# A change to a kernel

A Trainium2 kernel in raw Bass. Each change is traced through the code before it is run; then its result is given, and at the end why.

## The inputs

From the reference program:

~~~python
kernel_name = 'mk_metaformer_d1_conv_nhwc512_r4_4f874f'
~~~

The reference program's inputs, by name, type and shape:

~~~text
x: float32 [8, 16, 16, 128]
L0_conv_w_qkv: float32 [128, 384]
L0_conv_q_gamma: float32 [16]
L0_conv_q_beta: float32 [16]
L0_conv_k_gamma: float32 [16]
L0_conv_k_beta: float32 [16]
L0_ffn_gate_w: float32 [8, 128]
L0_ffn_gate_b: float32 [8]
L0_ffn_w1: float32 [8, 128, 512]
L0_ffn_b1: float32 [8, 512]
L0_ffn_w2: float32 [8, 512, 128]
L0_ffn_b2: float32 [8, 128]
~~~

## The kernel

This version passes the check below. Parts that the changes do not touch are left out, as marked.

~~~python
from contextlib import ExitStack
import numpy as np
import concourse.bass as bass
from concourse import mybir
F32 = mybir.dt.float32
F16 = mybir.dt.float16
BF16 = mybir.dt.bfloat16
I32 = mybir.dt.int32
U16 = mybir.dt.uint16
U32 = mybir.dt.uint32
ALU = mybir.AluOpType
ACT = mybir.ActivationFunctionType
AX = mybir.AxisListType.X
P = 128
HEADS, DH = 8, 16
TOPK = 2
CAP_FACTOR = 1.2
LN_C_EPS, LN_H_EPS, LN_T_EPS = 1e-6, 1e-5, 1e-5
UPPER_DIGITS = (4, 4, 3, 3)
LOWER_DIGITS = (3, 3, 3, 3, 4)
def build(nc, x, w_qkv, q_gamma, q_beta, k_gamma, k_beta, gate_w, gate_b, w1, b1, w2, b2, out):
    B, L, W, C = x.shape
    N = L * W
    T = B * N
    E, _, HID = w1.shape
    NT = T // P
    TPB = N // P
    HC = HID // P
    CAP = int(CAP_FACTOR * T / E)
    CHUNKS = [(c * P, min(P, CAP - c * P)) for c in range(-(-CAP // P))]
    NC = len(CHUNKS)
    LAST, HALF = NC - 1, P // 2
    assert CHUNKS[LAST][1] <= HALF and E % 2 == 0
    TE = NT * E
    ROW = C + 2 * E
    SPILL = (2 + E) * T
    MAJ = 32
    SUB = P // MAJ
    CM = NC * SUB
    GROUPS = ((0, 2), (2, 4), (4, 8))
    PER_PAIR = 2 * NC + 1
    ROUNDS = [(half, sum(ds[i + 1:]), d) for half, ds in enumerate((UPPER_DIGITS, LOWER_DIGITS)) for i, d in enumerate(ds)]
    NR = len(ROUNDS)
    CAND = 2 ** max(d for _, _, d in ROUNDS) - 1
    FAR = 4096.0
    CUTS = (0, 3 * NT // 8, 3 * NT // 4, NT)
    GATHERS_AFTER = (10, 3, 4, 3)
    QUARTERS = [(q * NT // 4, (q + 1) * NT // 4) for q in range(4)]
    X_PARTS = [(0, 1), (1, 2), (2, B // 2), (B // 2, B)]
    def part_of(b):
        return next(n for n, (_, end) in enumerate(X_PARTS) if b < end)
    assert C == P and TE == P and HEADS * DH == C
    x_d = x.rearrange("b l w c -> (b l w) c").rearrange("(t p) c -> p t c", p=P)
    out_rows = out.rearrange("b l w c -> (b l w) c")
    out_d = out_rows.rearrange("(t p) c -> p t c", p=P)
    table = nc.dram_tensor("table", [T, ROW], F32, kind="Internal").ap()
    table_d = table.rearrange("(t p) c -> p t c", p=P)
    parts = nc.dram_tensor("parts", [SPILL + (E // 2 + 1) * P, C], F32, kind="Internal").ap()
    parts_d = parts[0:2 * T, :].rearrange("(k t p) c -> p k t c", k=2, p=P)
    parts_flat = parts[0:2 * T, :].rearrange("(p t) c -> p (t c)", p=P)
    with ExitStack() as ctx:
        def sb(name, shape, dt=F32):
            return ctx.enter_context(nc.sbuf_tensor(name, shape, dt))
        def sem(name):
            return ctx.enter_context(nc.semaphore(name))
        x_sb = sb("x_sb", [P, NT, C])
        wqkv = sb("wqkv", [C, 3 * C])
        vecs = sb("vecs", [P, 4, DH])
        gate_rows = sb("gate_rows", [E, C])
        gate_bias = sb("gate_bias", [P, E])
        b1_rows = sb("b1_rows", [E * HC, P])
        b2_sb = sb("b2_sb", [P, E, C])
        w1_sb = sb("w1_sb", [C, E, HID])
        w2_sb = sb("w2_sb", [P, E, HC, C])
        ident = sb("ident", [P, P])
        ones = sb("ones", [P, P])
        head_mask = sb("head_mask", [P, P])
        sqrt_first = sb("sqrt_first", [P, 1])
        head_mean = sb("head_mean", [P, P])
        upto = sb("upto", [P, P], BF16)
# ... lines 81 to 86 left out
        third_up = sb("third_up", [P, E])
        zeros = sb("zeros", [P, 8 * C])
        token16 = sb("token16", [P, NT], F16)
        iota_maj = sb("iota_maj", [P, MAJ, NT], U16)
# ... lines 91 to 102 left out
        w_c = sb("w_c", [C, 3 * C])
        w_sum = sb("w_sum", [C, 2 * HEADS])
        q_rows = sb("q_rows", [1, 2, HEADS, DH])
        q_cols = sb("q_cols", [P, 2])
        kbeta_rows = sb("kbeta_rows", [P, HEADS, DH])
        stat = sb("stat", [P, NT, 6])
        mv = sb("mv", [P, NT, 2])
# ... lines 110 to 116 left out
        ksq = sb("ksq", [P, NT, C])
        kss = sb("kss", [P, NT, HEADS])
        kq_var = sb("kq_var", [P, NT, 2, HEADS])
        kq_std = sb("kq_std", [P, NT, 2, HEADS])
        kq_rstd = sb("kq_rstd", [P, NT, 2, HEADS])
        kn = ksq
        dots = sb("dots", [P, B, P])
        att = sb("att", [P, NT, C])
        xb = sb("xb", [P, NT, C])
        x1 = att
        stat2 = sb("stat2", [P, NT, 6])
        mv2 = sb("mv2", [P, NT, 2])
        std2 = sb("std2", [P, NT])
        rstd2 = sb("rstd2", [P, NT])
        rows = sb("rows", [P, NT, ROW])
        x1T = xT
        shift2 = sb("shift2", [P, NT])
        gate_c = sb("gate_c", [E, C])
        gate_sum = sb("gate_sum", [E, 1])
# ... lines 136 to 150 left out
        choice = sb("choice", [P, NT, E])
        rows_index = rows[:, :, C + E:ROW].bitcast(U32)
        upper = sb("upper", [P, NT, E], U16)
        lower = sb("lower", [P, NT, E], U16)
# ... lines 155 to 178 left out
        PAIR_ROWS = 2 * LAST + 1
# ... lines 180 to 188 left out
        TAILS = E // 2 + 1
# ... lines 190 to 192 left out
        banks = [ctx.enter_context(nc.psum_tensor(f"bank{i}", [P, 512], F32)) for i in range(8)]
        ps_T, ps_q, ps_kv, ps_d, ps_o, ps_T1, ps_qss, misc = banks
        ps_logit = misc[:, 0:TE]
        ps_small = misc[:, 256:512]
# ... lines 197 to 200 left out
        ps_grids = [banks[6], banks[4], banks[7]]
        ps_indexes = [banks[3], banks[5], banks[6]]
        ps_tails = [banks[0], banks[0], banks[4]]
        ps_cnt = banks[7]
        x_in = [sem(f"x_in{n}") for n in range(len(X_PARTS))]
        wqkv_in, vecs_in, gate_in, b_in, w1_in, w2_in = (sem(n) for n in (
            "wqkv_in", "vecs_in", "gate_in", "b_in", "w1_in", "w2_in"))
        pool_step, dve_step = sem("pool_step"), sem("dve_step")
        ident_ready, const_ready, warm_ready = sem("ident_ready"), sem("const_ready"), sem("warm_ready")
        wh_ready, wv_ready, wmean_done, wc_ready, vec_ready, gatec_ready = (
            sem("wh_ready"), sem("wv_ready"), sem("wmean_done"), sem("wc_ready"), sem("vec_ready"), sem("gatec_ready"))
        rows_ready = sem("rows_ready")
        cols_T, cols_ready, eps_ready = sem("cols_T"), sem("cols_ready"), sem("eps_ready")
        gate_T, b1T_done = sem("gate_T"), sem("b1T_done")
        var_ready, std_ready, rstd_ready = sem("var_ready"), sem("std_ready"), sem("rstd_ready")
        T_done, T_copied = sem("T_done"), sem("T_copied")
        q_done, q_copied, kv_done, kv_copied = sem("q_done"), sem("q_copied"), sem("kv_done"), sem("kv_copied")
        qss_done, kqvar_ready, kqstd_ready, kqrstd_ready, kn_ready = (
            sem("qss_done"), sem("kqvar_ready"), sem("kqstd_ready"), sem("kqrstd_ready"), sem("kn_ready"))
        d_done, dots_ready, o_done, o_used, x1_ready = (
            sem("d_done"), sem("dots_ready"), sem("o_done"), sem("o_used"), sem("x1_ready"))
        var2_ready, std2_ready, shift2_ready, x2_ready = (
            sem("var2_ready"), sem("std2_ready"), sem("shift2_ready"), sem("x2_ready"))
        T1_done, T1_copied, logit_done = sem("T1_done"), sem("T1_copied"), sem("logit_done")
        shifted_ready, exp_ready, routed_ready = sem("shifted_ready"), sem("exp_ready"), sem("routed_ready")
        compared, summed, member_ready, run_done = (
            sem("compared"), sem("summed"), sem("member_ready"), sem("run_done"))
        onehot_ready, grid_done, grid_ready, index_done, index_ready = (
            sem("onehot_ready"), sem("grid_done"), sem("grid_ready"), sem("index_done"), sem("index_ready"))
        pair_gathered = [sem(f"pair_gathered{g}") for g in range(E // 2)]
        gathered = [sem(f"gathered{e}") for e in range(E)]
        xgT_done, xgT_ready, h_done, h_ready, y_done, y_ready = (
            sem("xgT_done"), sem("xgT_ready"), sem("h_done"), sem("h_ready"), sem("y_done"), sem("y_ready"))
        table_out, cleared, chosen = sem("table_out"), sem("cleared"), sem("chosen")
        pool_started = sem("pool_started")
        zeros_ready, put_early, put_last = sem("zeros_ready"), sem("put_early"), sem("put_last")
        first_in = [sem(f"first_in{q}") for q in range(4)]
        second_in = [sem(f"second_in{q}") for q in range(4)]
        summed_out, out_done = sem("summed_out"), sem("out_done")
        block = ctx.enter_context(nc.Block())
        def img(b):
            return slice(b * TPB, (b + 1) * TPB)
        def cols(b):
            return slice(b * N, (b + 1) * N)
        def xg_chunk(e, c):
            if c < LAST:
                return xg[:, e // 2, e % 2 * LAST + c, :]
            at = e % 2 * HALF
            return xg[at:at + CHUNKS[LAST][1], e // 2, 2 * LAST, :]
        EARLY_PUTS = LAST * (E - 1) + E // 2
        def tail_of(e):
            return (E // 2, 0) if e == E - 1 else (e // 2, e % 2 * HALF)
        def group_of(e):
            return next((e0, e1) for e0, e1 in GROUPS if e0 <= e < e1)
        def index_at(e, c):
            e0, _ = group_of(e)
            return e0 // 2 * PER_PAIR + (e - e0) * NC + c
        def tail_index_at(e):
            e0, e1 = group_of(e)
            return e0 // 2 * PER_PAIR + (e1 - e0) * NC + (e - e0) // 2
        STEPS = B + 5
        def live(b):
            return 0 <= b < B
        @block.sync
        def _(sp):
            for n, (b0, b1_) in enumerate(X_PARTS):
                part = slice(b0 * TPB, b1_ * TPB)
                sp.dma_start(x_sb[:, part, :], x_d[:, part, :]).then_inc(x_in[n], 16)
                if n == 0:
                    sp.dma_start(wqkv[:, :], w_qkv).then_inc(wqkv_in, 16)
                if n == 1:
                    for k, v in enumerate((q_gamma, q_beta, k_gamma, k_beta)):
                        sp.dma_start(vecs[:, k, :], v.partition_broadcast(P)).then_inc(vecs_in, 16)
                    sp.dma_start(gate_rows[:, :], gate_w).then_inc(gate_in, 16)
            sp.dma_start(gate_bias[:, :], gate_b.partition_broadcast(P)).then_inc(gate_in, 16)
            sp.dma_start(b1_rows[:, :], b1.rearrange("e (c p) -> (e c) p", p=P)).then_inc(b_in, 16)
            sp.dma_start(w1_sb[:, :, :], w1.rearrange("e c h -> c e h")).then_inc(w1_in, 16)
            sp.dma_start(w2_sb[:, :, :, :].rearrange("p e c d -> p (e c) d"),
                         w2.rearrange("e (c p) d -> p (e c) d", p=P)).then_inc(w2_in, 16)
            sp.dma_start(b2_sb[:, :, :].rearrange("p e c -> p (e c)"),
                         b2.rearrange("e c -> (e c)").partition_broadcast(P)).then_inc(b_in, 16)
            sp.wait_ge(zeros_ready, 1)
            for n in range(4):
                sp.dma_start(parts_flat[:, n * 8 * C:(n + 1) * 8 * C], zeros[:, :]).then_inc(cleared, 16)
            sp.wait_ge(x2_ready, NT)
            sp.wait_ge(routed_ready, 2)
            sp.dma_start(table_d, rows[:, :, :]).then_inc(table_out, 16)
            sp.wait_ge(table_out, 16)
            sp.wait_ge(cleared, 64)
            sp.wait_ge(put_early, 16 * EARLY_PUTS)
            for q, (t0, t1) in enumerate(QUARTERS):
                sp.dma_start(first_part[:, t0:t1, :], parts_d[:, 0, t0:t1, :]).then_inc(first_in[q], 16)
            sp.wait_ge(put_last, 16 * NC)
            for q, (t0, t1) in enumerate(QUARTERS):
                sp.dma_start(second_part[:, t0:t1, :], parts_d[:, 1, t0:t1, :]).then_inc(second_in[q], 16)
            for q, (t0, t1) in enumerate(QUARTERS):
                sp.wait_ge(summed_out, q + 1)
                sp.dma_start(out_d[:, t0:t1, :], x1[:, t0:t1, :]).then_inc(out_done, 16)
            sp.wait_ge(out_done, 64)
        @block.gpsimd
        def _(pool):
            steps = [0]
            def link(ins):
                steps[0] += 1
                ins.then_inc(pool_step, 1)
                pool.wait_ge(pool_step, steps[0])
            pool.memset(eps[:, 0:1], LN_C_EPS)
            pool.memset(eps[:, 1:2], LN_H_EPS).then_inc(eps_ready, 1)
            pool.memset(warm_rhs[:, :], 0.0).then_inc(warm_ready, 1)
            link(pool.memset(ident[:, :], 0.0))
            pool.affine_select(out=ident[:, :], in_=ident[:, :], compare_op=ALU.not_equal, fill=1.0,
                               base=0, pattern=[[-1, P]], channel_multiplier=1).then_inc(ident_ready, 1)
            pool.memset(col_mean[:, :], 1.0 / C)
            link(pool.memset(ones[:, :], 1.0))
            hm = head_mask[:, :].rearrange("p (h d) -> p h d", d=DH)
            link(pool.affine_select(out=hm, in_=ones[:, :].rearrange("p (h d) -> p h d", d=DH),
                                    compare_op=ALU.is_ge, fill=0.0, base=0,
                                    pattern=[[-DH, HEADS], [0, DH]], channel_multiplier=1))
            link(pool.affine_select(out=hm, in_=hm, compare_op=ALU.is_ge, fill=0.0, base=DH - 1,
                                    pattern=[[DH, HEADS], [0, DH]], channel_multiplier=-1))
            pool.tensor_scalar(head_mean[:, :], head_mask[:, :], 1.0 / N, None, ALU.mult).then_inc(const_ready, 1)
            def late_constants():
# ... lines 323 to 333 left out
                pool.memset(expert_run[:, :], 1.0)
                pool.iota(digits[:, :, :], [[1, CAND], [0, E]], base=1, channel_multiplier=0, allow_small_or_imprecise_dtypes=True)
                pool.iota(token_id[:, :], [[P, NT]], base=0, channel_multiplier=1, allow_small_or_imprecise_dtypes=True)
                pool.iota(token16[:, :], [[P, NT]], base=0, channel_multiplier=1, allow_small_or_imprecise_dtypes=True)
                pool.iota(iota_maj[:, :, :], [[1, MAJ], [0, NT]], base=0, channel_multiplier=0, allow_small_or_imprecise_dtypes=True)
                pool.iota(iota_cm[:, :, :], [[1, CM], [0, NT]], base=0, channel_multiplier=0, allow_small_or_imprecise_dtypes=True)
                pool.memset(spread[:, :, :], 0.0)
                link(pool.affine_select(out=own_block[:, :], in_=ones[:, 0:P // MAJ], compare_op=ALU.is_ge, fill=0.0, base=0,
                                        pattern=[[-MAJ, P // MAJ]], channel_multiplier=1))
                pool.affine_select(out=own_block[:, :], in_=own_block[:, :], compare_op=ALU.is_ge, fill=0.0, base=MAJ - 1,
                                   pattern=[[MAJ, P // MAJ]], channel_multiplier=-1)
                link(pool.tensor_tensor(fold64[:, :], ident[:, 0:P // 2], ident[:, P // 2:P], ALU.add))
                link(pool.tensor_tensor(fold32[:, :], fold64[:, 0:MAJ], fold64[:, MAJ:2 * MAJ], ALU.add))
                pool.memset(tile_run[:, :, :, 0:1], 0.0)
                pool.memset(expert_run[:, :].rearrange("p (t e) -> p t e", e=E)[:, :, 0:1], 0.0)
                for b in range(SUB):
                    ins = pool.tensor_copy(spread[:, b, b * MAJ:(b + 1) * MAJ], fold32[:, :])
                ins.then_inc(const_ready, 1)
            def scale_k(b):
                def by_head(a):
                    return a.rearrange("p t (h d) -> p t h d", d=DH)
                pool.wait_ge(kv_copied, 4 * b + 2)
                pool.wait_ge(kqrstd_ready, b + 1)
                link(pool.tensor_tensor(by_head(kn[:, img(b), :]), by_head(kv[:, img(b), 0:C]),
                                        kq_rstd[:, img(b), 0, :].unsqueeze(3).broadcast_to([P, TPB, HEADS, DH]), ALU.mult))
                pool.tensor_tensor(by_head(kn[:, img(b), :]), by_head(kn[:, img(b), :]),
                                   vecs[:, 2, :].unsqueeze(1).unsqueeze(1).broadcast_to([P, TPB, HEADS, DH]),
                                   ALU.mult).then_inc(kn_ready, 1)
            def residual(b):
                pool.wait_ge(o_used, b + 1)
                pool.tensor_tensor(x1[:, img(b), :], att[:, img(b), :], xb[:, img(b), :], ALU.add).then_inc(x1_ready, 1)
            pool.memset(zeros[:, :], 0.0).then_inc(zeros_ready, 1)
            pool.memset(y_tail[:, :, :], 0.0)
            pool.iota(tail_rows[:, :], [[P, TAILS]], base=SPILL, channel_multiplier=1)
            pool.iota(third_up[:, :], [[T, E]], base=3 * T, channel_multiplier=0, allow_small_or_imprecise_dtypes=True)
            pool.iota(spill_id[:, :, :], [[P, NT], [T, E]], base=2 * T, channel_multiplier=1,
                      allow_small_or_imprecise_dtypes=True)
            pool.wait_ge(vecs_in, 64)
            pool.tensor_copy(kbeta_rows[:, :, :],
                             vecs[:, 3, :].unsqueeze(1).broadcast_to([P, HEADS, DH])).then_inc(vec_ready, 1)
            for s in range(STEPS):
                if live(s - 3):
                    residual(s - 3)
                if live(s - 1):
                    scale_k(s - 1)
            late_constants()
            def gather(e, c):
                pool.wait_ge(index_ready, 2 * GROUPS.index(group_of(e)) + (1 if c < LAST else 2))
                if c < LAST:
                    pool.indirect_dma_start(
                        out=xg_chunk(e, c), out_offset=None, in_=table,
                        in_offset=bass.IndirectOffsetOnAxis(ap=index[:, index_at(e, c):index_at(e, c) + 1], axis=0)).then_inc(gathered[e], 16)
                else:
                    pool.indirect_dma_start(
                        out=xg[:, e // 2, 2 * LAST, :], out_offset=None, in_=table,
                        in_offset=bass.IndirectOffsetOnAxis(ap=index[:, tail_index_at(e):tail_index_at(e) + 1], axis=0)
                    ).then_inc(pair_gathered[e // 2], 16)
            pool.wait_ge(chosen, 1)
            pool.tensor_copy(rows[:, :, C:C + E], g3[:, :, :]).then_inc(routed_ready, 1)
            link(pool.tensor_scalar(choice[:, :, :], choice[:, :, :], float(T), None, ALU.mult))
            link(pool.tensor_tensor(choice[:, :, :], choice[:, :, :],
                                    third_up[:, :].unsqueeze(1).broadcast_to([P, NT, E]), ALU.subtract))
            link(pool.tensor_tensor(choice[:, :, :], choice[:, :, :], g4[:, :, :], ALU.mult))
            link(pool.tensor_tensor(choice[:, :, :], choice[:, :, :], spill_id[:, :, :], ALU.add))
            pool.tensor_copy(rows_index, choice[:, :, :]).then_inc(routed_ready, 1)
            def put(e):
                done = put_last if e == E - 1 else put_early
                if e == 0:
                    pool.wait_ge(cleared, 64)
                for c in range(LAST):
                    at = e % 2 * LAST + c
                    pool.wait_ge(y_ready, NC * e + c + 1)
                    pool.indirect_dma_start(
                        out=parts, out_offset=bass.IndirectOffsetOnAxis(
                            ap=xg_rows[:, e // 2, at, C + E + e:C + E + e + 1], axis=0),
                        in_=y[:, e, c, :], in_offset=None).then_inc(done, 16)
                if e % 2 == 1 or e == E - 2:
                    tail, _ = tail_of(e)
                    n = HALF if e >= E - 2 else P
                    pool.wait_ge(y_ready, NC * (e + 1))
                    pool.indirect_dma_start(
                        out=parts, out_offset=bass.IndirectOffsetOnAxis(ap=tail_rows[0:n, tail:tail + 1], axis=0),
                        in_=y_tail[0:n, tail, :], in_offset=None).then_inc(done, 16)
# ... lines 417 to 434 left out
        def _(act):
            def copy_xT(b):
                act.wait_ge(T_done, b + 1)
                act.activation(xT[:, cols(b)], ps_T[:, 0:N], ACT.Copy).then_inc(T_copied, 1)
            def token_std(b):
                act.wait_ge(var_ready, b + 1)
                act.activation(std[:, img(b)], mv[:, img(b), 1], ACT.Sqrt, bias=eps[:, 0:1]).then_inc(std_ready, 1)
            act.wait_ge(eps_ready, 1)
            act.activation(sqrt_first[:, :], eps[:, 0:1], ACT.Sqrt)
            act.wait_ge(wqkv_in, 16)
            act.activation(w_h[:, 2 * C:3 * C], wqkv[:, 2 * C:3 * C], ACT.Copy).then_inc(wv_ready, 1)
            copy_xT(0)
            token_std(0)
            act.wait_ge(vecs_in, 64)
            act.activation(q_rows[:, :, :, :], vecs[0:1, 0:2, :].unsqueeze(2).broadcast_to([1, 2, HEADS, DH]),
                           ACT.Copy).then_inc(rows_ready, 1)
            act.wait_ge(cols_T, 1)
            act.activation(q_cols[:, :], ps_small[:, 0:2], ACT.Copy).then_inc(cols_ready, 1)
            act.wait_ge(cols_ready, 1)
            for s in range(STEPS):
                if live(s + 1):
                    copy_xT(s + 1)
                if live(s + 1):
                    token_std(s + 1)
                if live(s):
                    act.wait_ge(q_done, s + 1)
                    act.activation(qsqT[:, cols(s)], ps_q[:, 0:N], ACT.Square).then_inc(q_copied, 1)
                    act.activation(qT[:, cols(s)], ps_q[:, 0:N], ACT.Copy, scale=q_cols[:, 0:1]).then_inc(q_copied, 1)
                if live(s - 1):
                    act.wait_ge(kqvar_ready, s)
                    act.activation(kq_std[:, img(s - 1), :, :], kq_var[:, img(s - 1), :, :], ACT.Sqrt,
                                   bias=zero1[:, :]).then_inc(kqstd_ready, 1)
                if live(s):
                    src = ps_kv[:, :].rearrange("p (t c) -> p t c", t=TPB)
                    act.wait_ge(kv_done, s + 1)
                    act.activation(ksq[:, img(s), :], src[:, :, 0:C], ACT.Square).then_inc(kv_copied, 1)
                    act.activation(kv[:, img(s), 0:C], src[:, :, 0:C], ACT.Copy).then_inc(kv_copied, 1)
                    act.wait_ge(rstd_ready, s + 1)
                    for i in range(TPB):
                        t = s * TPB + i
                        act.activation(kv[:, t, C:2 * C], src[:, i, C:2 * C], ACT.Copy,
                                       scale=rstd[:, t:t + 1]).then_inc(kv_copied, 1)
                if live(s - 4):
                    act.wait_ge(T1_done, s - 3)
                    act.activation(x1T[:, cols(s - 4)], ps_T1[:, 0:N], ACT.Copy).then_inc(T1_copied, 1)
            act.wait_ge(var2_ready, 1)
            act.activation(std2[:, :], mv2[:, :, 1], ACT.Sqrt, bias=eps[:, 1:2]).then_inc(std2_ready, 1)
            act.wait_ge(shifted_ready, 1)
            act.activation(expd[:, :, :], shifted[:, :, :], ACT.Exp).then_inc(exp_ready, 1)
            act.wait_ge(shift2_ready, 1)
            for t in range(NT):
                act.activation(rows[:, t, 0:C], x1[:, t, :], ACT.Identity, bias=shift2[:, t:t + 1],
                               scale=rstd2[:, t:t + 1]).then_inc(x2_ready, 1)
            def tokens_in(e):
                act.wait_ge(xgT_done, e + 1)
                act.activation(xgT[:, e % 2, :], ps_x[:, 0:CAP], ACT.Copy).then_inc(xgT_ready, 1)
            act.activation(gelu_first[:, :], eps[:, 0:1], ACT.Gelu)
            tokens_in(0)
            for e in range(E):
                if e == 1:
                    tokens_in(1)
                for c in range(HC):
                    act.wait_ge(h_done, HC * e + c + 1)
                    if e >= 2 and c == 0:
                        act.wait_ge(y_done, NC * (e - 1))
                    act.activation(hid[:, e % 2, c, :], ps_h[c][:, 0:CAP], ACT.Gelu,
                                   bias=b1T[:, e * HC + c:e * HC + c + 1]).then_inc(h_ready, 1)
        @block.vector
        def _(dve):
            steps = [0]
            def link(ins):
                steps[0] += 1
                ins.then_inc(dve_step, 1)
                dve.wait_ge(dve_step, steps[0])
            def stats(b):
                dve.wait_ge(x_in[part_of(b)], 16)
                for t in range(b * TPB, (b + 1) * TPB):
                    ins = dve.bn_stats(stat[:, t, :], x_sb[:, t, :])
                link(ins)
                for t in range(b * TPB, (b + 1) * TPB):
                    ins = dve.bn_aggr(mv[:, t, :], stat[:, t, :])
                ins.then_inc(var_ready, 1)
            def stats_rest(b):
                dve.wait_ge(var_ready, b + 1)
                dve.tensor_scalar(eps_var[:, img(b)], mv[:, img(b), 1], LN_C_EPS, LN_H_EPS, ALU.add, ALU.mult)
                dve.wait_ge(std_ready, b + 1)
                dve.reciprocal(rstd[:, img(b)], std[:, img(b)]).then_inc(rstd_ready, 1)
            stats(0)
            dve.wait_ge(wqkv_in, 16)
            wv = wqkv[:, 0:2 * C].rearrange("p (h d) -> p h d", d=DH)
            link(dve.tensor_reduce(w_sum[:, :], wv, AX, ALU.add))
            dve.scalar_tensor_tensor(w_h[:, 0:2 * C].rearrange("p (h d) -> p h d", d=DH),
                                     w_sum[:, :].unsqueeze(2).broadcast_to([C, 2 * HEADS, DH]), -1.0 / DH, wv,
                                     ALU.mult, ALU.add).then_inc(wh_ready, 1)
            dve.memset(zero1[:, :], 0.0)
            stats_rest(0)
            stats(1)
            dve.wait_ge(wmean_done, 1)
            dve.tensor_tensor(w_c[:, :], w_h[:, :], ps_T1[:, 0:3 * C], ALU.subtract).then_inc(wc_ready, 1)
            for b in range(2, 4):
                stats(b)
            stats_rest(1)
            for s in range(STEPS):
                if live(s - 1):
                    b = s - 1
                    token_part = eps_var[:, img(b)].unsqueeze(2).broadcast_to([P, TPB, HEADS])
                    dve.wait_ge(kv_copied, 4 * b + 1)
                    link(dve.tensor_reduce(kss[:, img(b), :], ksq[:, img(b), :].rearrange("p t (h d) -> p t h d", d=DH),
                                           AX, ALU.add))
                    dve.scalar_tensor_tensor(kq_var[:, img(b), 0, :], kss[:, img(b), :], 1.0 / DH, token_part,
                                             ALU.mult, ALU.add)
                    dve.wait_ge(qss_done, b + 1)
                    dve.scalar_tensor_tensor(kq_var[:, img(b), 1, :],
                                             ps_qss[:, 0:TPB * HEADS].rearrange("p (t h) -> p t h", h=HEADS), 1.0 / DH,
                                             token_part, ALU.mult, ALU.add).then_inc(kqvar_ready, 1)
                if s == 1:
                    dve.wait_ge(gate_in, 32)
                    link(dve.tensor_reduce(gate_sum[:, :], gate_rows[:, :], AX, ALU.add))
                    dve.scalar_tensor_tensor(gate_c[:, :], gate_sum[:, :].broadcast_to([E, C]), -1.0 / C, gate_rows[:, :],
                                             ALU.mult, ALU.add).then_inc(gatec_ready, 1)
                if s == 3:
                    dve.wait_ge(gate_T, 1)
                    dve.tensor_copy(gateT[:, :], ps_small[:, 8:8 + E])
                if live(s - 3):
                    b = s - 3
                    dve.wait_ge(kqrstd_ready, b + 1)
                    dve.wait_ge(o_done, b + 1)
                    dve.tensor_tensor(att[:, img(b), :].rearrange("p t (h d) -> p t h d", d=DH),
                                      ps_o[:, 0:TPB * P].rearrange("p (t h d) -> p t h d", h=HEADS, d=DH),
                                      kq_rstd[:, img(b), 1, :].unsqueeze(3).broadcast_to([P, TPB, HEADS, DH]), ALU.mult)
                    dve.tensor_tensor(xb[:, img(b), :], x_sb[:, img(b), :],
                                      ps_o[:, TPB * P:TPB * P + P].unsqueeze(1).broadcast_to([P, TPB, P]),
                                      ALU.add).then_inc(o_used, 1)
                if live(s - 1):
# ... lines 569 to 576 left out
                if live(s - 4):
                    b = s - 4
                    dve.wait_ge(x1_ready, b + 1)
                    for i in range(TPB):
                        ins = dve.bn_stats(stat2[:, b * TPB + i, :], x1[:, b * TPB + i, :])
                    link(ins)
                    for i in range(TPB):
# ... lines 584 to 588 left out
            dve.wait_ge(std2_ready, 1)
            link(dve.reciprocal(rstd2[:, :], std2[:, :]))
            def per_tile(s):
                return s[:, :].unsqueeze(2).broadcast_to([P, NT, E])
            dve.wait_ge(logit_done, B)
            link(dve.tensor_tensor(logit[:, :, :], ps_logit.rearrange("p (t e) -> p t e", e=E), per_tile(rstd2), ALU.mult))
            link(dve.tensor_tensor(logit[:, :, :], logit[:, :, :],
                                   gate_bias[:, :].unsqueeze(1).broadcast_to([P, NT, E]), ALU.add))
            link(dve.tensor_reduce(s1[:, :], logit[:, :, :], AX, ALU.max))
            dve.tensor_tensor(shifted[:, :, :], logit[:, :, :], per_tile(s1), ALU.subtract).then_inc(shifted_ready, 1)
            dve.scalar_tensor_tensor(shift2[:, :], mv2[:, :, 0], -1.0, rstd2[:, :], ALU.mult, ALU.mult).then_inc(shift2_ready, 1)
            dve.wait_ge(exp_ready, 1)
            dve.scalar_tensor_tensor(g1[:, :, :], expd[:, :, :], 1.0, expd[:, :, :], ALU.is_lt, ALU.mult)
# ... lines 602 to 620 left out
            for r, (half, shift, d) in enumerate(ROUNDS):
                n = 2 ** d - 1
                found = best[:, r + half, 0, :]
                if (half, r) == (1, len(UPPER_DIGITS)):
                    upper_found = best[:, r, 0, :].unsqueeze(1).broadcast_to([P, NT, E])
                    dve.tensor_tensor(below_all[:, :, :], upper[:, :, :], upper_found, ALU.is_gt)
                    link(dve.tensor_tensor(same_upper[:, :, :], upper[:, :, :], upper_found, ALU.is_equal))
# ... lines 628 to 632 left out
                link(dve.scalar_tensor_tensor(cand[:, r % 2, 0:n, :], digits[:, 0:n, :], float(2 ** shift),
                                              found.unsqueeze(1).broadcast_to([P, n, E]), ALU.mult, ALU.add))
                source = keys if half else upper
                for t0, t1 in zip(CUTS, CUTS[1:]):
# ... lines 637 to 675 left out
            def onehot_tok(g, t0=0, t1=NT):
                e0, e1 = GROUPS[g]
                m, n = e1 - e0, t1 - t0
                link(dve.tensor_tensor(oh_cm[:, e0:e1, :, t0:t1],
                                       cm[:, e0:e1, t0:t1].unsqueeze(2).broadcast_to([P, m, CM, n]),
                                       iota_cm[:, :, t0:t1].unsqueeze(1).broadcast_to([P, m, CM, n]), ALU.is_equal))
                dve.tensor_tensor(oh_tok[:, e0:e1, :, t0:t1].rearrange("p e n t -> p (e n) t"),
                                  oh_cm[:, e0:e1, :, t0:t1].rearrange("p e n t -> p (e n) t"),
                                  token16[:, t0:t1].unsqueeze(1).broadcast_to([P, m * CM, n]), ALU.mult)
            def onehot_maj(g, t0=0, t1=NT):
                e0, e1 = GROUPS[g]
                m, n = e1 - e0, t1 - t0
                dve.tensor_tensor(oh_maj[:, e0:e1, :, t0:t1],
                                  maj[:, e0:e1, t0:t1].unsqueeze(2).broadcast_to([P, m, MAJ, n]),
                                  iota_maj[:, :, t0:t1].unsqueeze(1).broadcast_to([P, m, MAJ, n]),
                                  ALU.is_equal).then_inc(onehot_ready, 1)
            def copy_grid(g):
                e0, e1 = GROUPS[g]
                m = e1 - e0
                rows_of = slice(0, MAJ * m)
                dve.wait_ge(grid_done, g + 1)
                dve.tensor_tensor(grid[g][rows_of, :, :, :],
                                  ps_grids[g][rows_of, 0:CM * m].rearrange("p (e c b) -> p b e c", b=SUB, c=NC),
                                  own_block[rows_of, 0:m].unsqueeze(1).unsqueeze(3).broadcast_to([MAJ * m, SUB, m, NC]),
                                  ALU.mult).then_inc(grid_ready, 1)
            def copy_index(g):
                e0, e1 = GROUPS[g]
                at, n = e0 // 2 * PER_PAIR, (e1 - e0) // 2 * PER_PAIR
                m = e1 - e0
                dve.wait_ge(index_done, 2 * g + 1)
                dve.tensor_copy(index[:, at:at + m * NC], ps_indexes[g][:, 0:m * NC]).then_inc(index_ready, 1)
                dve.wait_ge(index_done, 2 * g + 2)
                dve.tensor_copy(index[:, at + m * NC:at + n], ps_tails[g][:, 0:m // 2]).then_inc(index_ready, 1)
            def tokens_in(e):
                dve.wait_ge(xgT_done, e + 1)
                if e >= 2:
                    dve.wait_ge(h_done, HC * (e - 1))
                dve.tensor_copy(xgT[:, e % 2, :], ps_x[:, 0:CAP]).then_inc(xgT_ready, 1)
# ... lines 714 to 727 left out
            def tokens_out(e):
                for c, (_, n) in enumerate(CHUNKS):
                    at = e % 2 * HALF if c == LAST else 0
                    own = slice(at, at + n)
                    dve.wait_ge(y_done, NC * e + c + 1)
                    slot_of, to = tail_of(e)
                    target = y[:, e, c, :] if c < LAST else y_tail[to:to + n, slot_of, :]
                    dve.scalar_tensor_tensor(target, ps_ys[(NC * e + c) % 2][own, 0:C],
                                             xg_chunk(e, c)[:, C + e:C + e + 1], wb2[own, e % 2, c, :],
                                             ALU.mult, ALU.add).then_inc(y_ready, 1)
# ... lines 738 to 765 left out
            for q, (t0, t1) in enumerate(QUARTERS):
                dve.wait_ge(second_in[q], 16)
                dve.tensor_tensor(x1[:, t0:t1, :], x1[:, t0:t1, :], second_part[:, t0:t1, :],
                                  ALU.add).then_inc(summed_out, 1)
        @block.tensor
        def _(pe):
            def keep_warm(bank, times, width=512):
                for _ in range(times):
                    pe.matmul(bank[:, 0:width], warm_rhs[:, 0:P], warm_rhs[:, 0:width], start=True, stop=True)
            def transpose_x(b):
                pe.wait_ge(x_in[part_of(b)], 16)
                if b == 0:
                    pe.wait_ge(ident_ready, 1)
                else:
                    pe.wait_ge(T_copied, b)
                for i in range(TPB):
                    ins = pe.transpose(ps_T[:, i * P:(i + 1) * P], x_sb[:, b * TPB + i, :], ident[:, :])
                ins.then_inc(T_done, 1)
            def project(b):
# ... lines 785 to 787 left out
                else:
                    pe.wait_ge(q_copied, 2 * b)
                pe.matmul(ps_q[:, 0:N], w_c[:, 0:C], xT[:, cols(b)], start=True, stop=True).then_inc(q_done, 1)
                if b >= 1:
                    pe.wait_ge(kv_copied, 4 * b)
                for i in range(TPB):
                    t = b * TPB + i
                    ins = pe.matmul(ps_kv[:, i * 2 * C:(i + 1) * 2 * C], xT[:, t * P:(t + 1) * P],
                                    w_c[:, C:3 * C], start=True, stop=True)
                ins.then_inc(kv_done, 1)
            def sum_q(b):
                pe.wait_ge(q_copied, 2 * b + 1)
                if b == 0:
                    pe.wait_ge(const_ready, 1)
                else:
                    pe.wait_ge(kqvar_ready, b)
                for i in range(TPB):
                    t = b * TPB + i
                    ins = pe.matmul(ps_qss[:, i * HEADS:(i + 1) * HEADS], qsqT[:, t * P:(t + 1) * P],
                                    head_mask[:, ::DH], start=True, stop=True)
                ins.then_inc(qss_done, 1)
            def correlate(b):
                if b == 0:
                    pe.wait_ge(vec_ready, 1)
                pe.wait_ge(kn_ready, b + 1)
                pe.wait_ge(kv_copied, 4 * (b + 1))
# ... lines 814 to 822 left out
            def attend(b):
                pe.wait_ge(q_copied, 2 * (b + 1))
                pe.wait_ge(dots_ready, b + 1)
                if b >= 1:
                    pe.wait_ge(o_used, b)
                for i in range(TPB):
                    t = b * TPB + i
                    pe.matmul(ps_o[:, i * P:(i + 1) * P], qT[:, t * P:(t + 1) * P], dots[:, b, :],
                              start=True, stop=True)
                pe.matmul(ps_o[:, TPB * P:TPB * P + P], q_cols[:, 1:2].broadcast_to([P, P]), dots[:, b, :],
                          start=True, stop=True).then_inc(o_done, 1)
            def transpose_x1(b):
                pe.wait_ge(x1_ready, b + 1)
                if b >= 1:
                    pe.wait_ge(T1_copied, b)
                for i in range(TPB):
                    ins = pe.transpose(ps_T1[:, i * P:(i + 1) * P], x1[:, b * TPB + i, :], ident[:, :])
                ins.then_inc(T1_done, 1)
            def gate(b):
                pe.wait_ge(T1_copied, b + 1)
                for i in range(TPB):
                    t = b * TPB + i
                    ins = pe.matmul(ps_logit[:, t * E:(t + 1) * E], x1T[:, t * P:(t + 1) * P], gateT[:, :],
                                    start=True, stop=True)
                ins.then_inc(logit_done, 1)
            pe.wait_ge(warm_ready, 1)
            keep_warm(ps_d, 4)
            transpose_x(0)
            keep_warm(ps_d, 3)
            pe.wait_ge(wv_ready, 1)
            pe.wait_ge(wh_ready, 1)
            pe.wait_ge(const_ready, 1)
            pe.matmul(ps_T1[:, 0:3 * C], col_mean[:, :], w_h[:, :], start=True, stop=True).then_inc(wmean_done, 1)
            transpose_x(1)
            pe.wait_ge(rows_ready, 1)
            for k in range(2):
                ins = pe.transpose(ps_small[:, k:k + 1], q_rows[0:1, k, :, :].rearrange("p h d -> p (h d)"), ident[0:1, 0:1])
            ins.then_inc(cols_T, 1)
            keep_warm(ps_d, 2)
            for s in range(STEPS):
                if s >= 1 and live(s + 1):
                    transpose_x(s + 1)
# ... lines 865 to 872 left out
                if s == 2:
                    pe.wait_ge(gatec_ready, 1)
                    pe.wait_ge(cols_ready, 1)
                    pe.transpose(ps_small[:, 8:8 + E], gate_c[:, :], ident[0:E, 0:E]).then_inc(gate_T, 1)
                if live(s - 4):
                    transpose_x1(s - 4)
                if live(s - 5):
                    gate(s - 5)
            pe.wait_ge(b_in, 32)
            pe.transpose(ps_T[:, 0:E * HC], b1_rows[:, :], ident[0:E * HC, 0:E * HC]).then_inc(b1T_done, 1)
            keep_warm(ps_kv, 20)
            pe.wait_ge(const_ready, 2)
# ... lines 885 to 894 left out
            gt, eq = (ps_run[:, k * TE:(k + 1) * TE] for k in range(2))
            all_gt = members[:, 0, :, NT - 1].unsqueeze(2).broadcast_to([P, E, NT])
            pe.wait_ge(member_ready, 1)
            pe.matmul(ps_run, upto[:, :], member[:, :, :, :].rearrange("p k e t -> p (k e t)"), start=True, stop=False)
            pe.matmul(gt, minus_far[:, :], member[:, 0, :, :].rearrange("p e t -> p (e t)"), start=False, stop=False)
            keep_warm(ps_kv, 1)
            pe.wait_ge(member_ready, 2)
            pe.matmul(ps_run, ones16[:, :], members[:, :, :, :].rearrange("p k e t -> p (k e t)"), start=False, stop=False)
            pe.matmul(gt.rearrange("p (e t) -> p e t", e=E), minus16[:, :], all_gt, start=False, stop=False)
            pe.matmul(eq.rearrange("p (e t) -> p e t", e=E), ones16[:, :], all_gt, start=False, stop=True).then_inc(run_done, 1)
            keep_warm(ps_kv, 10)
            def find_tokens(g, t0=0, t1=NT):
                e0, e1 = GROUPS[g]
                pe.wait_ge(onehot_ready, g + 2 if g else 1 + t0 // (NT // 2))
                m = e1 - e0
                majors = oh_maj[:, e0:e1, :, :].rearrange("p e n t -> p (e n) t")
                minors = oh_tok[:, e0:e1, :, :].rearrange("p e n t -> p (e n) t")
                for t in range(t0, t1):
                    ins = pe.matmul(ps_grids[g][0:MAJ * m, 0:CM * m], majors[:, :, t], minors[:, :, t],
                                    start=(t == 0), stop=(t == NT - 1))
                if t1 == NT:
                    ins.then_inc(grid_done, 1)
# ... lines 917 to 932 left out
            def tokens_in(e):
                pe.wait_ge(gathered[e], 16 * LAST)
                pe.wait_ge(pair_gathered[e // 2], 16)
                if e >= 1:
                    pe.wait_ge(xgT_ready, e)
                for c, (at, n) in enumerate(CHUNKS):
                    rows_at = e % 2 * HALF if c == LAST else 0
                    own = slice(rows_at, rows_at + n)
                    ins = pe.transpose(ps_x[:, at:at + n], xg_chunk(e, c)[:, 0:C], ident[own, own])
                ins.then_inc(xgT_done, 1)
            def up_chunk(e, c):
                if e >= 1:
                    pe.wait_ge(h_ready, HC * (e - 1) + c + 1)
                pe.matmul(ps_h[c][:, 0:CAP], w1_sb[:, e, c * P:(c + 1) * P], xgT[:, e % 2, :],
                          start=True, stop=True).then_inc(h_done, 1)
            def up(e):
                pe.wait_ge(xgT_ready, e + 1)
                for c in range(HC):
                    up_chunk(e, c)
            def down_chunk(e, k):
                if NC * e + k >= 2:
                    pe.wait_ge(y_ready, NC * e + k - 1)
                at, n = CHUNKS[k]
                y_at = e % 2 * HALF if k == LAST else 0
                for c in range(HC):
                    if k == 0:
                        pe.wait_ge(h_ready, HC * e + c + 1)
                    ins = pe.matmul(ps_ys[(NC * e + k) % 2][y_at:y_at + n, 0:C], hid[:, e % 2, c, at:at + n],
                                    w2_sb[:, e, c, :], start=(c == 0), stop=(c == HC - 1))
                ins.then_inc(y_done, 1)
            def down(e):
                for k in range(NC):
                    down_chunk(e, k)
# ... lines 966 to 981 left out
_INS = ['x', 'L0_conv_w_qkv', 'L0_conv_q_gamma', 'L0_conv_q_beta', 'L0_conv_k_gamma', 'L0_conv_k_beta',
        'L0_ffn_gate_w', 'L0_ffn_gate_b', 'L0_ffn_w1', 'L0_ffn_b1', 'L0_ffn_w2', 'L0_ffn_b2']
def kernel(**inputs):
# ... lines 985 to 990 left out
    for name in _INS:
        a = _np.ascontiguousarray(inputs[name])
        arrays[f"in_{name}_dram"] = a
        args.append(nc.dram_tensor(f"in_{name}_dram", a.shape, _mybir.dt.from_np(a.dtype), kind="ExternalInput").ap())
    shape = inputs['x'].shape
    out = nc.dram_tensor("out_0_dram", shape, _mybir.dt.float32, kind="ExternalOutput").ap()
# ... lines 997 to 1000 left out
~~~

## The check

Each version is built for the chip and then run in the instruction-level simulator with its race detector on. The run must end, and the outputs must be finite and agree with the reference within bounds. A version can fail by a data race, a semaphore race, a deadlock, NaN or inf, wrong values, a read of memory that it has not written, or a refusal by the build. The simulator fills memory that was never written with NaN and refuses most reads of bytes that still belong to an earlier tile. The race detector takes semaphore waits and drains, with what follows from them, as order. Queue order serves between TensorE's matmuls and transposes, except in the row-tile case below; on another engine it does not order a compute instruction's write after an earlier compute instruction's read, whatever the distance. It also counts as data races, when nothing orders them, two engines on one PSUM bank and 32-partition quadrant, reads included; two matmuls from different row tiles of one tiling mode into one bank and quadrant; and two Pool instructions in which different Q7 cores both read or both write the same 16 partitions, the cores being counted from each operand's start partition. A wait on an engine's compute instruction covers its earlier compute instructions. Most reads of SBUF or PSUM bytes last written under another tensor's name are refused, padding included.

## Change 1, to the kernel above

~~~diff
--- before.py
+++ after.py
@@ -65,7 +65,8 @@
             return ctx.enter_context(nc.semaphore(name))
         x_sb = sb("x_sb", [P, NT, C])
         wqkv = sb("wqkv", [C, 3 * C])
-        vecs = sb("vecs", [P, 4, DH])
+        halves = sb("halves", [2, 2 * DH + E // 2])
+        vecs = sb("vecs", [P, 2, DH])
         gate_rows = sb("gate_rows", [E, C])
         gate_bias = sb("gate_bias", [P, E])
         b1_rows = sb("b1_rows", [E * HC, P])
@@ -210,6 +211,7 @@
         wh_ready, wv_ready, wmean_done, wc_ready, vec_ready, gatec_ready = (
             sem("wh_ready"), sem("wv_ready"), sem("wmean_done"), sem("wc_ready"), sem("vec_ready"), sem("gatec_ready"))
         rows_ready = sem("rows_ready")
+        vecs_spread, vecs_ready = sem("vecs_spread"), sem("vecs_ready")
         cols_T, cols_ready, eps_ready = sem("cols_T"), sem("cols_ready"), sem("eps_ready")
         gate_T, b1T_done = sem("gate_T"), sem("b1T_done")
         var_ready, std_ready, rstd_ready = sem("var_ready"), sem("std_ready"), sem("rstd_ready")
@@ -270,9 +272,9 @@
                     sp.dma_start(wqkv[:, :], w_qkv).then_inc(wqkv_in, 16)
                 if n == 1:
                     for k, v in enumerate((q_gamma, q_beta, k_gamma, k_beta)):
-                        sp.dma_start(vecs[:, k, :], v.partition_broadcast(P)).then_inc(vecs_in, 16)
+                        sp.dma_start(halves[:, k * DH // 2:(k + 1) * DH // 2], v.rearrange("(a d) -> a d", a=2)).then_inc(vecs_in, 16)
+                    sp.dma_start(halves[:, 2 * DH:2 * DH + E // 2], gate_b.rearrange("(a e) -> a e", a=2)).then_inc(vecs_in, 16)
                     sp.dma_start(gate_rows[:, :], gate_w).then_inc(gate_in, 16)
-            sp.dma_start(gate_bias[:, :], gate_b.partition_broadcast(P)).then_inc(gate_in, 16)
             sp.dma_start(b1_rows[:, :], b1.rearrange("e (c p) -> (e c) p", p=P)).then_inc(b_in, 16)
             sp.dma_start(w1_sb[:, :, :], w1.rearrange("e c h -> c e h")).then_inc(w1_in, 16)
             sp.dma_start(w2_sb[:, :, :, :].rearrange("p e c d -> p (e c) d"),
@@ -280,13 +282,13 @@
             sp.dma_start(b2_sb[:, :, :].rearrange("p e c -> p (e c)"),
                          b2.rearrange("e c -> (e c)").partition_broadcast(P)).then_inc(b_in, 16)
             sp.wait_ge(zeros_ready, 1)
-            for n in range(4):
-                sp.dma_start(parts_flat[:, n * 8 * C:(n + 1) * 8 * C], zeros[:, :]).then_inc(cleared, 16)
-            sp.wait_ge(x2_ready, NT)
+            sp.dma_start(parts_flat.rearrange("p (n c) -> p n c", n=4),
+                         zeros[:, :].unsqueeze(1).broadcast_to([P, 4, 8 * C])).then_inc(cleared, 16)
+            sp.wait_ge(x2_ready, 1)
             sp.wait_ge(routed_ready, 2)
             sp.dma_start(table_d, rows[:, :, :]).then_inc(table_out, 16)
             sp.wait_ge(table_out, 16)
-            sp.wait_ge(cleared, 64)
+            sp.wait_ge(cleared, 16)
             sp.wait_ge(put_early, 16 * EARLY_PUTS)
             for q, (t0, t1) in enumerate(QUARTERS):
                 sp.dma_start(first_part[:, t0:t1, :], parts_d[:, 0, t0:t1, :]).then_inc(first_in[q], 16)
@@ -357,7 +359,7 @@
                 link(pool.tensor_tensor(by_head(kn[:, img(b), :]), by_head(kv[:, img(b), 0:C]),
                                         kq_rstd[:, img(b), 0, :].unsqueeze(3).broadcast_to([P, TPB, HEADS, DH]), ALU.mult))
                 pool.tensor_tensor(by_head(kn[:, img(b), :]), by_head(kn[:, img(b), :]),
-                                   vecs[:, 2, :].unsqueeze(1).unsqueeze(1).broadcast_to([P, TPB, HEADS, DH]),
+                                   vecs[:, 0, :].unsqueeze(1).unsqueeze(1).broadcast_to([P, TPB, HEADS, DH]),
                                    ALU.mult).then_inc(kn_ready, 1)
             def residual(b):
                 pool.wait_ge(o_used, b + 1)
@@ -368,9 +370,9 @@
             pool.iota(third_up[:, :], [[T, E]], base=3 * T, channel_multiplier=0, allow_small_or_imprecise_dtypes=True)
             pool.iota(spill_id[:, :, :], [[P, NT], [T, E]], base=2 * T, channel_multiplier=1,
                       allow_small_or_imprecise_dtypes=True)
-            pool.wait_ge(vecs_in, 64)
+            pool.wait_ge(vecs_ready, 1)
             pool.tensor_copy(kbeta_rows[:, :, :],
-                             vecs[:, 3, :].unsqueeze(1).broadcast_to([P, HEADS, DH])).then_inc(vec_ready, 1)
+                             vecs[:, 1, :].unsqueeze(1).broadcast_to([P, HEADS, DH])).then_inc(vec_ready, 1)
             for s in range(STEPS):
                 if live(s - 3):
                     residual(s - 3)
@@ -399,7 +401,7 @@
             def put(e):
                 done = put_last if e == E - 1 else put_early
                 if e == 0:
-                    pool.wait_ge(cleared, 64)
+                    pool.wait_ge(cleared, 16)
                 for c in range(LAST):
                     at = e % 2 * LAST + c
                     pool.wait_ge(y_ready, NC * e + c + 1)
@@ -445,9 +447,6 @@
             act.activation(w_h[:, 2 * C:3 * C], wqkv[:, 2 * C:3 * C], ACT.Copy).then_inc(wv_ready, 1)
             copy_xT(0)
             token_std(0)
-            act.wait_ge(vecs_in, 64)
-            act.activation(q_rows[:, :, :, :], vecs[0:1, 0:2, :].unsqueeze(2).broadcast_to([1, 2, HEADS, DH]),
-                           ACT.Copy).then_inc(rows_ready, 1)
             act.wait_ge(cols_T, 1)
             act.activation(q_cols[:, :], ps_small[:, 0:2], ACT.Copy).then_inc(cols_ready, 1)
             act.wait_ge(cols_ready, 1)
@@ -483,8 +482,9 @@
             act.activation(expd[:, :, :], shifted[:, :, :], ACT.Exp).then_inc(exp_ready, 1)
             act.wait_ge(shift2_ready, 1)
             for t in range(NT):
-                act.activation(rows[:, t, 0:C], x1[:, t, :], ACT.Identity, bias=shift2[:, t:t + 1],
-                               scale=rstd2[:, t:t + 1]).then_inc(x2_ready, 1)
+                ins = act.activation(rows[:, t, 0:C], x1[:, t, :], ACT.Identity, bias=shift2[:, t:t + 1],
+                                     scale=rstd2[:, t:t + 1])
+            ins.then_inc(x2_ready, 1)
             def tokens_in(e):
                 act.wait_ge(xgT_done, e + 1)
                 act.activation(xgT[:, e % 2, :], ps_x[:, 0:CAP], ACT.Copy).then_inc(xgT_ready, 1)
@@ -527,6 +527,16 @@
                                      w_sum[:, :].unsqueeze(2).broadcast_to([C, 2 * HEADS, DH]), -1.0 / DH, wv,
                                      ALU.mult, ALU.add).then_inc(wh_ready, 1)
             dve.memset(zero1[:, :], 0.0)
+            halves_of = ps_o[:, 0:2 * (2 * DH + E // 2)].rearrange("p (a n) -> p a n", a=2)
+            spread_vecs = halves_of[:, :, 0:2 * DH].rearrange("p a (k d) -> p k a d", k=4)
+            dve.wait_ge(vecs_spread, 1)
+            for k in range(2):
+                ins = dve.tensor_copy(q_rows[:, k, :, :].rearrange("p h (a d) -> p h a d", a=2),
+                                      spread_vecs[0:1, k, :, :].unsqueeze(1).broadcast_to([1, HEADS, 2, DH // 2]))
+            ins.then_inc(rows_ready, 1)
+            dve.tensor_copy(vecs[:, :, :].rearrange("p k (a d) -> p k a d", a=2),
+                            spread_vecs[:, 2:4, :, :]).then_inc(vecs_ready, 1)
+            dve.tensor_copy(gate_bias[:, :].rearrange("p (a e) -> p a e", a=2), halves_of[:, :, 2 * DH:2 * DH + E // 2])
             stats_rest(0)
             stats(1)
             dve.wait_ge(wmean_done, 1)
@@ -548,7 +558,7 @@
                                              ps_qss[:, 0:TPB * HEADS].rearrange("p (t h) -> p t h", h=HEADS), 1.0 / DH,
                                              token_part, ALU.mult, ALU.add).then_inc(kqvar_ready, 1)
                 if s == 1:
-                    dve.wait_ge(gate_in, 32)
+                    dve.wait_ge(gate_in, 16)
                     link(dve.tensor_reduce(gate_sum[:, :], gate_rows[:, :], AX, ALU.add))
                     dve.scalar_tensor_tensor(gate_c[:, :], gate_sum[:, :].broadcast_to([E, C]), -1.0 / C, gate_rows[:, :],
                                              ALU.mult, ALU.add).then_inc(gatec_ready, 1)
@@ -849,6 +859,12 @@
             keep_warm(ps_d, 4)
             transpose_x(0)
             keep_warm(ps_d, 3)
+            pe.wait_ge(vecs_in, 80)
+            n = 2 * DH + E // 2
+            for a in range(2):
+                ins = pe.matmul(ps_o[:, a * n:(a + 1) * n], ident[0:2, a:a + 1].broadcast_to([2, P]),
+                                halves[:, :], start=True, stop=True)
+            ins.then_inc(vecs_spread, 1)
             pe.wait_ge(wv_ready, 1)
             pe.wait_ge(wh_ready, 1)
             pe.wait_ge(const_ready, 1)
~~~

### Trace

1. The diff in order.
- New `halves` [2, 36] fp32 (2*16 + 8//2 = 36); `vecs` shrinks from [P, 4, 16] to [P, 2, 16].
- New semaphores `vecs_spread` and `vecs_ready`.
- Sync: four vector loads and a `gate_b` load go into `halves`, all on `vecs_in`; the `gate_bias` DMA is removed.
- Sync: four clearing DMAs become one with a broadcast source. `cleared` falls from 64 to 16 and the `x2_ready` wait from NT to 1.
- Pool: `vecs` indices 2, 3 become 0, 1, the wait becomes `vecs_ready`, and `put` waits for `cleared` 16.
- ACT: the `q_rows` write and its `vecs_in` wait go; one `x2_ready` increment is left, after the loop.
- DVE: four copies out of `ps_o` (bank 4) into `q_rows`, `vecs` and `gate_bias`; `gate_in` wait 32 becomes 16.
- PE: wait `vecs_in` 80, then two matmuls into `ps_o`.

2. Is `halves` filled completely? For k = 0 the columns are 0:8, for k = 1 they are 8:16, and for k = 3 they are 24:32. Each source is 16 elements seen as [2, 8]. `gate_b` has 8 elements, seen as [2, 4], into columns 32:36. The columns are disjoint and both partitions are written. Five DMAs at 16 each give 80, and `pe.wait_ge(vecs_in, 80)` asks for the full total. The Trainium skill warns that an intermediate value on a shared semaphore does not tell which DMA landed; the total does, so this closes.

3. Do the matmuls give what the copies expect? `ident[0:2, a:a+1].broadcast_to([2, P])` is K = 2, M = 128, and `halves` is K = 2, N = 36. The result is out[m, n] = sum over k of ident[k, a] * halves[k, n] = halves[a, n] on all 128 partitions. For a = 0 columns 0:36 are written, for a = 1 columns 36:72; 288 bytes lie inside one 2 KiB bank. Both operands start at partition 0 and both are fp32. The second `start=True` clears the bank's written-bits, but per the Trainium skill's PSUM page only bits and not data, so the first 36 columns survive. Both matmuls share one row tile, and queue order serves.

4. Is `ident` ready? `transpose_x(0)` stands earlier on PE and holds `pe.wait_ge(ident_ready, 1)`. That covers the memset and the affine_select.

5. Copy shapes. `halves_of` is [P, 2, 36]. `spread_vecs` takes columns 0:32 as [P, 4, 2, 8] with steps 8, 36, 1.
- `q_rows[:, k]` is [1, 8, 16], seen as [1, 8, 2, 8]. The source [1, 2, 8] is broadcast to [1, 8, 2, 8]. Element (h, a*8+d) receives vector k's element a*8+d, which matches the removed ACT copy.
- `vecs` seen as [P, 2, 2, 8] receives `spread_vecs[:, 2:4]`: slot 0 is k_gamma, slot 1 is k_beta. Pool reads 0 in `scale_k` as gamma and 1 for `kbeta_rows` as beta. Both agree.
- `gate_bias` seen as [P, 2, 4] receives columns 32:36 of each half, so expert a*4+e gets its own bias.
All are DVE reads of PSUM and fp32 writes to SBUF, with at most three free dimensions.

6. Does every reader wait? The DVE copies follow `dve.wait_ge(vecs_spread, 1)`, on the second matmul, which covers the first. PE's transposes of `q_rows` follow `rows_ready` 1, carried by the k = 1 copy, which covers k = 0. Pool waits for `vecs_ready` 1 before its first `vecs` read, and `scale_k` comes later on the same queue. `gate_bias` is read by DVE at the logit add, after many `link` waits on later DVE instructions, which cover the copy.

7. Can `attend(0)` overwrite `ps_o` while a copy still reads it? The last reader is the `gate_bias` copy, which has no increment. After it, `stats_rest(0)` issues the reciprocal with `rstd_ready`. ACT waits for `rstd_ready` 1 before the `kv` value copies that raise `kv_copied` to 4. `correlate(0)` on PE waits for `kv_copied` 4, and `attend(0)` waits for `dots_ready` 1, which needs the correlation. So the write follows the reads. The rest of `correlate` is left out, but its wait is printed. Between the two new matmuls and `attend(0)`, PE's printed writes are to banks 0, 1, 2, 3, 5, 6 and 7, none to bank 4.

8. Deadlock over the new waits?
- PE at `vecs_in` 80: sync reaches these DMAs without any wait.
- DVE at `vecs_spread`: PE needs `warm_ready`, `x_in[0]`, `ident_ready` and `vecs_in`, none of them from DVE. DVE has already issued `wh_ready` by then.
- ACT at `cols_T`: PE first needs `wv_ready` (issued earlier on ACT), `wh_ready`, `const_ready`, then `T_copied` 1 from `copy_xT(0)`, earlier on ACT, and `rows_ready` from DVE.
- DVE next waits `std_ready` 1 from `token_std(0)`, ahead of the ACT wait for `cols_T`.
- Pool at `vecs_ready`: everything that DVE and PE need there (`warm_ready`, `ident_ready`) lies earlier on Pool.
There is no cycle.

9. Remaining users of the removed ACT wait: the printed ACT code reads no `vecs` afterwards. `gate_in` now has only the `gate_rows` DMA, 16 in total, and the wait asks 16.

10. The clearing DMA. With TE = 128 and E = 8, NT = 16 and T = 2048. `parts_flat` is [128, 32*128 = 4096], seen as [128, 4, 1024]; the source is `zeros` [128, 1024] broadcast over n with step 0. The Trainium skill's DMA page lets a source repeat, and each destination element is named once. Descriptors per engine are few. Sync and `put(0)` both wait for the full 16. The source is ready by `zeros_ready`.

11. `x2_ready`: the loop's last `ins` is the t = 15 activation, and ACT completion covers t = 0..14. Sync waits for 1, then `routed_ready` 2, before reading `rows`. No other printed waiter asks for NT.

12. Names and space. `n` set in the PE body is rebound locally in the helpers that use it, and `halves_of` and `spread_vecs` are new names. Per partition SBUF grows 144 - 128 = 16 bytes before padding. Semaphores grow by two from roughly a hundred.

13. Forecast. The riskiest new access is the uncounted `gate_bias` read of `ps_o` against `attend(0)`; the `rstd_ready` then `kv_copied` chain closes it. The index shuffles and totals agree. The left-out lines could hide a further user of `vecs` or `x2_ready`, but nothing printed points there. A pass is expected.

Verdict before the run: it passes the check (chance of passing: 90 in 100).

### Result

The version passed the check. It also gave the right result on a Trainium2 chip.

## Why change 1 passed

A near version read memory that it had not written, or went out of bounds:

~~~text
RuntimeError: Attempt to read data for sbuf tensor halves (id: 8) accessed memory that's partially uninitialized
~~~

From that version to this one:

~~~diff
--- before.py
+++ after.py
@@ -66,5 +66,5 @@
         x_sb = sb("x_sb", [P, NT, C])
         wqkv = sb("wqkv", [C, 3 * C])
-        halves = sb("halves", [2, 5, DH // 2])
+        halves = sb("halves", [2, 2 * DH + E // 2])
         vecs = sb("vecs", [P, 2, DH])
         gate_rows = sb("gate_rows", [E, C])
@@ -273,6 +273,6 @@
                 if n == 1:
                     for k, v in enumerate((q_gamma, q_beta, k_gamma, k_beta)):
-                        sp.dma_start(halves[:, k, :], v.rearrange("(a d) -> a d", a=2)).then_inc(vecs_in, 16)
-                    sp.dma_start(halves[:, 4, 0:E // 2], gate_b.rearrange("(a e) -> a e", a=2)).then_inc(vecs_in, 16)
+                        sp.dma_start(halves[:, k * DH // 2:(k + 1) * DH // 2], v.rearrange("(a d) -> a d", a=2)).then_inc(vecs_in, 16)
+                    sp.dma_start(halves[:, 2 * DH:2 * DH + E // 2], gate_b.rearrange("(a e) -> a e", a=2)).then_inc(vecs_in, 16)
                     sp.dma_start(gate_rows[:, :], gate_w).then_inc(gate_in, 16)
             sp.dma_start(b1_rows[:, :], b1.rearrange("e (c p) -> (e c) p", p=P)).then_inc(b_in, 16)
@@ -528,5 +528,6 @@
                                      ALU.mult, ALU.add).then_inc(wh_ready, 1)
             dve.memset(zero1[:, :], 0.0)
-            spread_vecs = ps_o[:, 0:5 * DH].rearrange("p (a k d) -> p k a d", a=2, k=5)
+            halves_of = ps_o[:, 0:2 * (2 * DH + E // 2)].rearrange("p (a n) -> p a n", a=2)
+            spread_vecs = halves_of[:, :, 0:2 * DH].rearrange("p a (k d) -> p k a d", k=4)
             dve.wait_ge(vecs_spread, 1)
             for k in range(2):
@@ -536,5 +537,5 @@
             dve.tensor_copy(vecs[:, :, :].rearrange("p k (a d) -> p k a d", a=2),
                             spread_vecs[:, 2:4, :, :]).then_inc(vecs_ready, 1)
-            dve.tensor_copy(gate_bias[:, :].rearrange("p (a e) -> p a e", a=2), spread_vecs[:, 4, :, 0:E // 2])
+            dve.tensor_copy(gate_bias[:, :].rearrange("p (a e) -> p a e", a=2), halves_of[:, :, 2 * DH:2 * DH + E // 2])
             stats_rest(0)
             stats(1)
@@ -860,7 +861,8 @@
             keep_warm(ps_d, 3)
             pe.wait_ge(vecs_in, 80)
+            n = 2 * DH + E // 2
             for a in range(2):
-                ins = pe.matmul(ps_o[:, a * 5 * DH // 2:(a + 1) * 5 * DH // 2], ident[0:2, a:a + 1].broadcast_to([2, P]),
-                                halves[:, :, :].rearrange("a k d -> a (k d)"), start=True, stop=True)
+                ins = pe.matmul(ps_o[:, a * n:(a + 1) * n], ident[0:2, a:a + 1].broadcast_to([2, P]),
+                                halves[:, :], start=True, stop=True)
             ins.then_inc(vecs_spread, 1)
             pe.wait_ge(wv_ready, 1)
~~~

The place most easily broken is the coverage of `halves`. The matmul reads `halves[:, :]` whole as its moving operand, so every one of the 36 columns on both partitions must have been written first. The four vector loads fill columns 0:8, 8:16, 16:24 and 24:32, and `halves[:, 2 * DH:2 * DH + E // 2]` fills 32:36. `sb("halves", [2, 2 * DH + E // 2])` has exactly those 36 columns, and `pe.wait_ge(vecs_in, 80)` waits for all five loads.

The near version declared `[2, 5, DH // 2]`, which is 40 columns. Its last load wrote only `halves[:, 4, 0:E // 2]`, four of the eight elements in slot 4, so columns 36:40 stayed unwritten. Its matmul took `halves[:, :, :].rearrange("a k d -> a (k d)")`, all 40. The message names `halves` as "partially uninitialized", which fits that read; the matmul is its only printed reader. Its DVE copy used only `0:E // 2` of that slot, so the unwritten columns would not have reached `gate_bias`. The rule, from the check, is that a matmul's read of unwritten memory fails even when the result is unused.

The trace in hindsight. The forecast was right. Step 2 decided it: it listed the columns for k = 0, 1 and 3 and the columns 32:36, leaving 16:24 for k = 2 to the same formula, noted that both partitions are written, and gave the total of 80, and step 3 fixed the matmul at N = 36. Recounted, 2*16 + 8//2 = 36, two results take 72 columns or 288 bytes, and five loads at 16 give 80.

Step 7 leans on `correlate`, partly left out, though the waits it uses are printed. The pass settles the doubt of step 13 about further users of `vecs` or `x2_ready` in left-out lines, and the freedom from deadlock argued in step 8.

To carry over. When several small loads are packed into one tile that a single matmul reads whole, add up the columns each load writes against the tile's declared width, padding of a short last slot included.
